# A change to a kernel

A Trainium2 kernel in raw Bass. Each change is traced through the code before it is run; then its result is given, and at the end why.

## The inputs

From the reference program:

~~~python
kernel_name = 'mk_prb_d2_jaxref_r8_2c4117'
~~~

The reference program's inputs, by name, type and shape:

~~~text
L0_attn_x: float32 [2, 1024, 128]
L0_attn_in_proj_w: float32 [512, 128]
L0_attn_conv_w: float32 [256, 1, 4]
L0_attn_conv_b: float32 [256]
L0_attn_A_log: float32 [256, 64]
L0_attn_B_w: float32 [64, 256]
L0_attn_C_w: float32 [64, 256]
L0_attn_D_param: float32 [256]
L0_attn_dt_w: float32 [256, 256]
L0_attn_dt_b: float32 [256]
L0_attn_out_proj_w: float32 [128, 256]
L0_attn_norm_w: float32 [128]
L0_ffn_router_gate: float32 [8, 128]
L0_ffn_w_gate: float32 [8, 512, 128]
L0_ffn_router_up: float32 [8, 128]
L0_ffn_w_up: float32 [8, 512, 128]
L0_ffn_router_down: float32 [8, 512]
L0_ffn_w_down: float32 [8, 128, 512]
L1_attn_Wq: float32 [16, 128, 64]
L1_attn_Wk: float32 [16, 128, 64]
L1_attn_Wv: float32 [16, 128, 64]
L1_attn_Wo: float32 [1024, 128]
L1_attn_gamma: float32 [128]
L1_attn_beta: float32 [128]
L1_ffn_w_up: float32 [512, 128]
L1_ffn_w_down: float32 [128, 512]
~~~

## The kernel

This version passes the check below. Parts that the changes do not touch are left out, as marked.

~~~python
import numpy as np
import concourse.bass as bass
from concourse import mybir
from collections import namedtuple
from contextlib import ExitStack
FP32 = mybir.dt.float32
BF16 = mybir.dt.bfloat16
U32 = mybir.dt.uint32
ALU = mybir.AluOpType
ACT = mybir.ActivationFunctionType
AX = mybir.AxisListType
P = 128
B, S, D = 2, 1024, 128
T = B * S
NT = T // P
BLK = 512
INNER, STATE, KW = 256, 64, 4
DH = INNER // P
E, FF = 8, 512
KC = FF // P
# ... lines 21 to 24 left out
UN = 16
# ... lines 26 to 33 left out
def prepare(nc, d, m, ps):
    with ExitStack() as ctx:
        sb = lambda n, s, t=FP32: ctx.enter_context(nc.sbuf_tensor(n, s, t))
        sem = lambda n: ctx.enter_context(nc.semaphore(n))
# ... lines 38 to 61 left out
        top = sb("top", [P, NT * 2, E])
        idx = sb("idx", [P, NT * 2, E], U32)
        idf = sb("idf", [P, NT * 2, 2])
        dif = sb("dif", [P, NT * 2])
        pr = sb("pr", [P, NT * 2, 2])
        oh = sb("oh", [P, 2, NT * 2, E])
        cT = sb("cT", [P, 2, P])
        ld_x, ld_w, ld_e, ld_s, ld_c = sem("ld_x"), sem("ld_w"), sem("ld_e"), sem("ld_s"), sem("ld_c")
        consts = sem("p_consts")
        rr_in, rr_sqrt = sem("rr_in"), sem("rr_sqrt")
        v = sem("p_dve")
        a = sem("p_act")
        ln_done, xn_T, tok_T = sem("ln_done"), sem("xn_T"), sem("tok_T")
        zx_mm, xc_in, xc_done, z_done = sem("zx_mm"), sem("xc_in"), sem("xc_done"), sem("z_done")
        cv_ready, mm_dt, mm_bc, sp_abs, sp_rel, sp_ln, dt_done = [sem(n) for n in (
            "cv_ready", "mm_dt", "mm_bc", "sp_abs", "sp_rel", "sp_ln", "dt_done")]
        bc_hi, bc_done, rt_mm, rt_dif, rt_exp, cb_done, cb_T, cb_cp, cb_out, pt_out, lg = [sem(n) for n in (
            "bc_hi", "bc_done", "rt_mm", "rt_dif", "rt_exp", "cb_done", "cb_T", "cb_cp", "cb_out", "pt_out", "lg")]
        block = ctx.enter_context(nc.Block())
        @block.sync
        def _(sp):
            for h in range(4):
                sp.dma_start(X[:, 4 * h:4 * h + 4, :], d.x[:, 4 * h:4 * h + 4, :]).then_inc(ld_x, 16)
            sp.dma_start(m.ident[:, :], d.ident).then_inc(ld_c, 16)
            sp.dma_start(vec[:, :], d.vec).then_inc(ld_s, 16)
            sp.dma_start(w_inT[:, :], d.w_inT).then_inc(ld_w, 16)
            sp.dma_start(w_rT[:, :], d.w_rT).then_inc(ld_w, 16)
            sp.dma_start(w_bcT[:, :, :], d.w_bcT).then_inc(ld_w, 16)
            sp.dma_start(w_dtT[:, :, :], d.w_dtT).then_inc(ld_w, 16)
            sp.dma_start(m.iota8[:, :], d.iota8).then_inc(ld_w, 16)
            sp.dma_start(m.w_rdT[:, :, :], d.w_rdT).then_inc(ld_e, 16)
            sp.dma_start(m.sel[:, :, :, :], d.sel).then_inc(ld_e, 16)
            for g in range(2):
                sp.dma_start(m.wT[g][:, :, :], (d.w_gT, d.w_uT)[g]).then_inc(ld_e, 16)
            sp.dma_start(m.w_dnT[:, :, :, :], d.w_dnT).then_inc(ld_e, 16)
            sp.wait_ge(xc_done, 4)
            sp.dma_start(m.xc_dram, xc[:, :, :]).then_inc(cb_out, 16)
# ... lines 99 to 105 stand in the diff
                    for ic in range(UNITS):
                        r0 = q * STATE + ic * UN
                        o0 = q * 48 + part * UN
# ... lines 109 to 115 stand in the diff
            nc.gpsimd.memset(XP[:, :, 0:KW - 1], 0.0).then_inc(consts, 1)
            nc.gpsimd.memset(m.zeros[:, :], 0.0)
            nc.gpsimd.memset(m.PT[:, UNITS * B * 2, :], 0.0)
        @block.scalar
        def _(act):
            own = 0
            act.wait_ge(ld_s, 16)
            A_log = vec[:, V_A:V_A + DH * STATE].rearrange("p (c n) -> p c n", c=DH)
            nc.scalar.activation(m.A[:, :, :], A_log, ACT.Exp).then_inc(a, 1)
            act.wait_ge(a, 1)
            nc.scalar.mul(m.A[:, :, :], m.A[:, :, :], -1.0).then_inc(a, 1)
            act.wait_ge(rr_in, 1)
            nc.scalar.activation(rr[:, :, :], rr[:, :, :], ACT.Sqrt).then_inc(rr_sqrt, 1)
            for blk in range(4):
                for c in range(2):
                    act.wait_ge(zx_mm, 4 * blk + c + 1)
                    b, t0 = blk // 2, (blk % 2) * BLK
                    nc.scalar.copy(XP[:, c * B + b, KW - 1 + t0:KW - 1 + t0 + BLK], ps[4 + c][:, :]).then_inc(xc_in, 1)
                for c in range(2):
                    act.wait_ge(zx_mm, 4 * blk + 2 + c + 1)
                    nc.scalar.activation(sz[:, c, blk * BLK:(blk + 1) * BLK], ps[6 + c][:, :], ACT.Silu).then_inc(z_done, 1)
# ... lines 137 to 142 left out
            nc.scalar.activation(dif[:, :], dif[:, :], ACT.Exp).then_inc(rt_exp, 1)
            i = 0
            for blk in range(4):
                act.wait_ge(mm_bc, blk + 1)
                nc.scalar.copy(bc_p[0][:, blk * BLK:(blk + 1) * BLK], ps[6 + blk % 2][:, :]).then_inc(bc_hi, 1)
                for o in range(DH):
# ... lines 149 to 154 left out
                    nc.scalar.activation(ab[:, i % 2, :], ab[:, i % 2, :], ACT.Exp, scale=-1.0).then_inc(a, 1)
                    act.wait_ge(a, 2 + own)
# ... lines 157 to 159 left out
        def _(dve):
            cnt = [0]
            def link(ins):
                cnt[0] += 1
                ins.then_inc(v, 1)
                dve.wait_ge(v, cnt[0])
# ... lines 166 to 177 left out
            nc.vector.tensor_scalar(rr[:, 1, :], rr[:, 1, :], EPS_RMS, None, ALU.add).then_inc(rr_in, 1)
# ... lines 179 to 183 left out
            for t in range(NT):
                nc.vector.tensor_scalar(XR[:, t, :], xn[:, t, :], rms[:, t:t + 1], None, ALU.mult).then_inc(ln_done, 1)
            dve.wait_ge(ld_s, 16)
            nc.vector.tensor_copy(m.Dp[:, :], vec[:, V_D:V_D + DH])
            for q in range(4):
                dve.wait_ge(xn_T, 2 * q + 1)
                nc.vector.tensor_copy(m.xnT[:, q * BLK:(q + 1) * BLK], ps[4 + 2 * (q % 2)][:, :]).then_inc(tok_T, 1)
                dve.wait_ge(xn_T, 2 * q + 2)
                nc.vector.tensor_scalar(xrT[:, q * BLK:(q + 1) * BLK], ps[5 + 2 * (q % 2)][:, :], norm_w[:, 0:1], None, ALU.mult).then_inc(tok_T, 1)
            nc.vector.tensor_tensor(m.acc[:, :, :], X[:, :, :], xn[:, :, :], ALU.add).then_inc(lg, 1)
# ... lines 194 to 199 left out
            nc.vector.tensor_tensor(dif[:, :], top[:, :, 1], top[:, :, 0], ALU.subtract).then_inc(rt_dif, 1)
# ... lines 201 to 228 left out
            nc.vector.tensor_tensor(oh[:, 0, :, :], oh[:, 0, :, :], oh[:, 1, :, :], ALU.add).then_inc(cb_done, 1)
            dve.wait_ge(cb_T, 1)
            nc.vector.tensor_copy(cT[:, :, :].rearrange("p a n -> p (a n)"), ps[3][:, 0:2 * P]).then_inc(cb_cp, 1)
            i = 0
            for blk in range(4):
                c0 = slice(blk * BLK, (blk + 1) * BLK)
                dve.wait_ge(bc_hi, blk + 1)
                link(nc.vector.tensor_tensor(res[:, blk % 2, :], ps[6 + blk % 2][:, :], bc_p[0][:, c0], ALU.subtract))
                link(nc.vector.tensor_copy(bc_p[1][:, c0], res[:, blk % 2, :]))
                nc.vector.tensor_tensor(bc_p[2][:, c0], res[:, blk % 2, :], bc_p[1][:, c0], ALU.subtract).then_inc(bc_done, 1)
                for o in range(DH):
# ... lines 240 to 242 left out
                    nc.vector.scalar_tensor_tensor(m.dt[:, o, c0], ab[:, i % 2, :], 1e-4, rl[:, i % 2, :], ALU.add, ALU.add).then_inc(dt_done, 1)
# ... lines 244 to 248 left out
        def _(pe):
# ... lines 250 to 260 left out
            for blk in range(4):
                for c in range(4):
                    if blk:
                        pe.wait_ge(xc_in if c < 2 else z_done, 2 * (blk - 1) + c % 2 + 1)
# ... lines 265 to 278 left out
            for blk in range(4):
                if blk >= 2:
                    pe.wait_ge(bc_done, blk - 1)
                for k in range(DH):
                    ins = nc.tensor.matmul(ps[6 + blk % 2][:, :], lhsT=w_bcT[:, k, :], rhs=xc[:, k, blk * BLK:(blk + 1) * BLK],
                                           start=(k == 0), stop=(k == DH - 1))
                ins.then_inc(mm_bc, 1)
                for o in range(DH):
                    if i >= 2:
                        pe.wait_ge(dt_done, i - 1)
                    for k in range(DH):
                        ins = nc.tensor.matmul(ps[4 + i % 2][:, :], lhsT=w_dtT[:, k, o * P:(o + 1) * P], rhs=xc[:, k, blk * BLK:(blk + 1) * BLK],
                                               start=(k == 0), stop=(k == DH - 1))
                    ins.then_inc(mm_dt, 1)
                    i += 1
def scan_and_experts(nc, d, m, ps):
# ... lines 295 to 312 stand in the diff
        top = sb("topd", [P, E])
        idx = sb("idxd", [P, E], U32)
        idf = sb("idfd", [P, 2])
        dif = sb("difd", [P, 1])
        edif = sb("edif", [P, 1])
        pr = sb("prd", [P, 2])
        cd = sb("cd", [P, 2, E])
# ... lines 320 to 330 stand in the diff
            with eng.Fori(0, B, 1) as b:
                cb = b * (2 * STATE)
                with eng.Fori(0, 2, 1) as tc:
                    ct = tc * STATE
                    start_block(cb, ct)
                    with eng.Fori(0, UNITS, 1) as ic:
                        body(cb, ct, ic * UN)
                    end_block(cb, ct)
# ... lines 339 to 508 stand in the diff
                if s >= 2 or not isinstance(N, int):
                    pe.wait_ge(s_Bs, N + (OFF + s - 2 + 1))
                nc.tensor.matmul(psB[s % 2][:, :], lhsT=m.sel[:, 0, s % UN, :], rhs=units(q, s), start=True, stop=True).then_inc(s_psB, 1)
# ... lines 512 to 566 stand in the diff
        sem = lambda n: ctx.enter_context(nc.semaphore(n))
        yg = sb("yg", [P, 2, DH, BLK])
        w_oT = sb("w_oT", [P, DH, D])
        y = sb("y", [P, T // BLK, 2 * BLK])
        xc = sb("xc2", [P, DH, T])
        sz = sb("sz2", [P, DH, T])
        ld = sem("y_loaded")
        y_T, y_dx, y_gated, y_mm, y_acc = [sem(n) for n in ("y_T", "y_dx", "y_gated", "y_mm", "y_acc")]
        block = ctx.enter_context(nc.Block())
        NB4 = T // BLK
        @block.sync
        def _(sp):
            sp.dma_start(w_oT[:, :, :], d.w_oT).then_inc(ld, 16)
            sp.dma_start(y[:, :, :], m.y_dram.rearrange("k p c -> p k c")).then_inc(ld, 16)
            sp.dma_start(xc[:, :, :], m.xc_dram).then_inc(ld, 16)
            sp.dma_start(sz[:, :, :], m.sz_dram).then_inc(ld, 16)
        @block.tensor
        def _(pe):
            pe.wait_ge(ld, 64)
            for i in range(NB4 + 1):
                if i < NB4:
                    for h in range(DH):
                        if i >= 2:
                            pe.wait_ge(y_dx, 2 * (i - 2) + h + 1)
                        for t in range(4):
                            ins = nc.tensor.transpose(ps[2 * (i % 2) + h][:, t * P:(t + 1) * P], y[:, i, (t * DH + h) * P:(t * DH + h + 1) * P], m.ident[:, :])
                        ins.then_inc(y_T, 1)
                if i >= 1:
                    k = i - 1
                    pe.wait_ge(y_gated, 2 * k + 2)
                    if k >= 2:
                        pe.wait_ge(y_acc, k - 1)
                    for t in range(4):
                        for h in range(DH):
                            ins = nc.tensor.matmul(ps[4 + k % 2][:, t * P:(t + 1) * P], lhsT=yg[:, k % 2, h, t * P:(t + 1) * P], rhs=w_oT[:, h, :],
                                                   start=(h == 0), stop=(h == DH - 1))
                    ins.then_inc(y_mm, 1)
        @block.vector
        def _(dve):
            dve.wait_ge(ld, 64)
            for i in range(NB4 + 1):
                if i < NB4:
                    for h in range(DH):
                        c = slice(i * BLK, (i + 1) * BLK)
                        dve.wait_ge(y_T, 2 * i + h + 1)
                        if i >= 2:
                            dve.wait_ge(y_mm, i - 1)
                        nc.vector.scalar_tensor_tensor(yg[:, i % 2, h, :], xc[:, h, c], m.Dp[:, h:h + 1], ps[2 * (i % 2) + h][:, :],
                                                       ALU.mult, ALU.add).then_inc(y_dx, 1)
                        dve.wait_ge(y_dx, 2 * i + h + 1)
                        nc.vector.tensor_tensor(yg[:, i % 2, h, :], yg[:, i % 2, h, :], sz[:, h, c], ALU.mult).then_inc(y_gated, 1)
                if i >= 1:
                    k = i - 1
                    dve.wait_ge(y_mm, k + 1)
                    a = m.accx[:, 1 + 4 * k:5 + 4 * k, :].rearrange("p t h -> p (t h)")
                    nc.vector.tensor_tensor(a, ps[4 + k % 2][:, :], a, ALU.add).then_inc(y_acc, 1)
def second_norm(nc, d, m, ps):
    with ExitStack() as ctx:
        sb = lambda n, s, t=FP32: ctx.enter_context(nc.sbuf_tensor(n, s, t))
        sem = lambda n: ctx.enter_context(nc.semaphore(n))
        st6, mv, r1 = sb("n_st6", [P, NT, 6]), sb("n_mv", [P, NT, 2]), sb("n_r", [P, NT])
        v, n_in, n_sqrt, n_done, n_mm, n_cp = [sem(n) for n in ("n_dve", "n_in", "n_sqrt", "n_done", "n_mm", "n_cp")]
        block = ctx.enter_context(nc.Block())
        @block.vector
        def _(dve):
            cnt = [0]
            def link(ins):
                cnt[0] += 1
                ins.then_inc(v, 1)
                dve.wait_ge(v, cnt[0])
# ... lines 637 to 642 left out
            nc.vector.tensor_scalar(r1[:, :], mv[:, :, 1], EPS_LN, None, ALU.add).then_inc(n_in, 1)
            dve.wait_ge(n_sqrt, 1)
            link(nc.vector.reciprocal(r1[:, :], r1[:, :]))
            for t in range(NT):
                nc.vector.tensor_scalar(m.xn2[:, t, :], m.acc[:, t, :], mv[:, t, 0:1], r1[:, t:t + 1], ALU.subtract, ALU.mult).then_inc(n_done, 1)
            for q in range(4):
                dve.wait_ge(n_mm, q + 1)
                nc.vector.tensor_copy(m.xn2T[:, q * BLK:(q + 1) * BLK], ps[q][:, :]).then_inc(n_cp, 1)
# ... lines 651 to 653 left out
        def _(act):
            act.wait_ge(n_in, 1)
            nc.scalar.activation(r1[:, :], r1[:, :], ACT.Sqrt).then_inc(n_sqrt, 1)
        @block.tensor
        def _(pe):
            for q in range(4):
                pe.wait_ge(n_done, 4 * q + 4)
                for j in range(4):
                    ins = nc.tensor.transpose(ps[q][:, j * P:(j + 1) * P], m.xn2[:, 4 * q + j, :], m.ident[:, :])
                ins.then_inc(n_mm, 1)
def attention(nc, d, m, psum):
# ... lines 665 to 673 left out
    NE, NI, NP = len(entries), len(items), len(items) // 2
# ... lines 675 to 679 left out
    with ExitStack() as ctx:
        sb = lambda n, s, t=FP32: ctx.enter_context(nc.sbuf_tensor(n, s, t))
        sem = lambda n: ctx.enter_context(nc.semaphore(n))
# ... lines 683 to 702 left out
        OFF = 8
        block = ctx.enter_context(nc.Block())
        @block.sync
        def _(sp):
            sp.dma_start(wqkv[:, :, :], d.wqkv[0]).then_inc(a_w, 16)
            sp.dma_start(wo[:, 1:HP + 1, :], d.wo).then_inc(a_ld, 16)
            sp.dma_start(identb[:, :], d.identb).then_inc(a_ld, 16)
            sp.dma_start(maskb[:, :], d.maskb).then_inc(a_ld, 16)
            with sp.Fori(0, HP, 1) as hp:
                sp.wait_ge(s_full, hp * NE + (PRO + last_w + 1))
                sp.dma_start(wqkv[:, :, :].rearrange("p a e -> p (a e)"),
                             d.wqkv.rearrange("n p a e -> n p (a e)")[bass.ds(hp + 1, 1)].rearrange("n p e -> (n p) e")).then_inc(a_w, 16)
        @block.gpsimd
        def _(pool):
            nc.gpsimd.memset(wo[:, 0, :], 0.0).then_inc(a_z, 1)
            nc.gpsimd.memset(V[:, 1, :, :], 0.0).then_inc(a_z, 1)
            nc.gpsimd.memset(Pr[:, :, :], 0.0).then_inc(a_z, 1)
            nc.gpsimd.memset(PT[:, :, :], 0.0).then_inc(a_z, 1)
            nc.gpsimd.memset(rsum[:, :], 1.0)
            nc.gpsimd.memset(rinv[:, :], 1.0).then_inc(a_z, 1)
            nc.gpsimd.memset(O[:, :, :], 0.0).then_inc(a_z, 1)
        @block.tensor
        def _(pe):
# ... lines 726 to 731 left out
            def project(base, i, e, wbase):
                _, b, w, _ = e
# ... lines 734 to 744 left out
            def scores(base, i, e):
                _, b, qt, h = e
# ... lines 747 to 757 left out
            def values(base, k):
                _, b, qt, h = items[k % NI]
# ... lines 760 to 765 left out
            def turn(base, ebase, k):
                _, b, qt, h = items[k % NI]
# ... lines 768 to 808 left out
        def _(act):
# ... lines 810 to 812 left out
            def projected(base, kbase, i, e, k):
                _, b, w, _ = e
# ... lines 815 to 848 left out
        def _(dve):
# ... lines 850 to 854 left out
            def normalise(base, pbase, k):
                _, b, qt, h = items[k % NI]
# ... lines 857 to 868 left out
            def add(pbase, p):
                _, b, qt, _ = items[(2 * p) % NI]
# ... lines 871 to 896 left out
def ternary_and_last(nc, d, m, psum):
    with ExitStack() as ctx:
        sb = lambda n, s, t=FP32: ctx.enter_context(nc.sbuf_tensor(n, s, t))
        sem = lambda n: ctx.enter_context(nc.semaphore(n))
# ... lines 901 to 906 left out
        hh = sb("t_h", [P, 3, FF])
        hT = sb("t_hT", [P, 2, KC, P])
        sq = sb("t_sq", [P, FF])
# ... lines 910 to 919 left out
        block = ctx.enter_context(nc.Block())
        @block.sync
        def _(sp):
            sp.dma_start(w[0][:, :], d.t_upT).then_inc(t_ld, 16)
            sp.dma_start(w[1][:, :], d.t_dnT).then_inc(t_ld, 16)
            sp.dma_start(cst[:, :], d.half_mean).then_inc(t_ld, 16)
            sp.dma_start(gb[:, 0, :], d.gamma.to_broadcast([P, D])).then_inc(t_ld, 16)
            sp.dma_start(gb[:, 1, :], d.beta.to_broadcast([P, D])).then_inc(t_ld, 16)
            sp.wait_ge(t_f, 1)
            sp.dma_start(m.out, m.acc).then_inc(t_out, 16)
            sp.wait_ge(t_out, 16)
        @block.tensor
        def _(pe):
# ... lines 933 to 957 left out
        def _(act):
            act.wait_ge(t_x, 1)
            nc.scalar.activation(rx[:, :], ssx[:, :], ACT.Sqrt, scale=1.0 / D).then_inc(t_xs, 1)
            act.wait_ge(l_in, 1)
            nc.scalar.activation(r1[:, :], r1[:, :], ACT.Sqrt).then_inc(l_sqrt, 1)
            act.wait_ge(t_xs, 2)
            for t in range(NT):
                act.wait_ge(t_up, t + 1)
                if t >= 3:
                    act.wait_ge(t_hT, t - 2)
                    act.wait_ge(t_sq, t - 2)
                nc.scalar.activation(hh[:, t % 3, :], ps[t % 2], ACT.Gelu, scale=rx[:, t:t + 1]).then_inc(t_gelu, 1)
            act.wait_ge(t_sq, NT)
            nc.scalar.activation(rh[:, :], ssh[:, :], ACT.Sqrt, scale=1.0 / FF).then_inc(t_sqr, 1)
        @block.vector
        def _(dve):
            cnt = [0]
            def link(ins):
                cnt[0] += 1
                ins.then_inc(t_v, 1)
                dve.wait_ge(t_v, cnt[0])
            dve.wait_ge(t_ld, 80)
            nc.vector.tensor_reduce(asum[:, 0:1], w[0][:, :], AX.X, ALU.add, apply_absolute_value=True)
            nc.vector.tensor_reduce(asum[:, 1:2], w[1][:, :], AX.X, ALU.add, apply_absolute_value=True).then_inc(t_as, 1)
# ... lines 982 to 1000 left out
            nc.vector.tensor_scalar(r1[:, :], mv[:, :, 1], EPS_LN2, None, ALU.add).then_inc(l_in, 1)
            dve.wait_ge(t_xs, 1)
            link(nc.vector.tensor_scalar(rx[:, :], rx[:, :], EPS_T, None, ALU.add))
            nc.vector.reciprocal(rx[:, :], rx[:, :]).then_inc(t_xs, 1)
# ... lines 1005 to 1010 left out
            for t in range(NT + 1):
# ... lines 1012 to 1017 left out
                if t < NT:
# ... lines 1019 to 1021 left out
                    nc.vector.tensor_tensor_reduce(out=sq[:, :], in0=hh[:, t % 3, :], in1=hh[:, t % 3, :], scale=1.0, scalar=0.0,
                                                   op0=ALU.mult, op1=ALU.add, accum_out=ssh[:, t:t + 1]).then_inc(t_sq, 1)
# ... lines 1024 to 1037 left out
def both_layers(nc, d, out, stage=3):
    with ExitStack() as ctx:
        sb = lambda n, s, t=FP32: ctx.enter_context(nc.sbuf_tensor(n, s, t))
# ... lines 1041 to 1044 left out
        m.ident = sb("ident", [P, P])
        m.accx = sb("accx", [P, NT + 1, D])
        m.acc = m.accx[:, 1:NT + 1, :]
        m.one = sb("one", [P, 1])
        m.iota8 = sb("iota8", [P, E])
        with ExitStack() as c1:
            sb = lambda n, s, t=FP32: c1.enter_context(nc.sbuf_tensor(n, s, t))
            dram = lambda n, s: nc.dram_tensor(n, s, FP32, kind="Internal").ap()
            m.Dp = sb("Dp", [P, DH])
            with ExitStack() as c2:
                sb = lambda n, s, t=FP32: c2.enter_context(nc.sbuf_tensor(n, s, t))
                m.A = sb("A", [P, DH, STATE])
                m.dt = sb("dt", [P, DH, T])
                m.u_mem = sb("u", [P, DH * B * (KW - 1 + S)])
                m.u = m.u_mem[:, 0:DH * T].rearrange("p (h t) -> p h t", h=DH)
                m.PT = sb("PT", [P, UNITS * B * 2 + 1, BLK], BF16)
                m.sel = sb("sel", [96, 2, UN, P], BF16)
                m.zeros = sb("zeros", [P, BLK], BF16)
                m.xnT = sb("xnT", [P, T])
                m.wT = [sb("w_gT", [P, E, FF]), sb("w_uT", [P, E, FF])]
                m.w_dnT = sb("w_dnT", [P, KC, E, D])
# ... lines 1066 to 1072 stand in the diff
        m.xn2 = ctx.enter_context(nc.sbuf_tensor("xn2", [P, NT, D], FP32))
        m.xn2T = ctx.enter_context(nc.sbuf_tensor("xn2T", [P, T], FP32))
        m.yatt = ctx.enter_context(nc.sbuf_tensor("yatt", [P, NT, D], FP32))
        second_norm(nc, d, m, ps)
        attention(nc, d, m, psum)
        ternary_and_last(nc, d, m, psum)
def layout(i):
    bf16 = mybir.dt.np(BF16)
    c = np.ascontiguousarray
    half = lambda w: w.reshape(DH, P, -1).transpose(1, 0, 2)
    o = {}
    o["x"] = c(i["L0_attn_x"].reshape(NT, P, D).transpose(1, 0, 2))
    o["vec"] = c(np.concatenate([i["L0_attn_norm_w"].reshape(P, 1), half(i["L0_attn_conv_b"].reshape(INNER, 1)).reshape(P, -1),
                                 half(i["L0_attn_dt_b"].reshape(INNER, 1)).reshape(P, -1), half(i["L0_attn_D_param"].reshape(INNER, 1)).reshape(P, -1),
                                 half(i["L0_attn_conv_w"].reshape(INNER, KW)).reshape(P, -1), half(i["L0_attn_A_log"]).reshape(P, -1)], axis=1))
    o["w_inT"] = c(i["L0_attn_in_proj_w"].T)
    o["w_bcT"] = c(half(np.concatenate([i["L0_attn_B_w"], i["L0_attn_C_w"]], axis=0).T))
    o["w_dtT"] = c(half(i["L0_attn_dt_w"].T))
    o["w_oT"] = c(half(i["L0_attn_out_proj_w"].T))
# ... lines 1092 to 1127 left out
~~~

## The check

Each version is built for the chip and then run in the instruction-level simulator with its race detector on. The run must end, and the outputs must be finite and agree with the reference within bounds. A version can fail by a data race, a semaphore race, a deadlock, NaN or inf, wrong values, a read of memory that it has not written, or a refusal by the build. The simulator fills memory that was never written with NaN and refuses most reads of bytes that still belong to an earlier tile.

## Change 1, to the kernel above

~~~diff
--- before.py
+++ after.py
@@ -99,7 +99,8 @@
             sp.wait_ge(z_done, 8)
             sp.dma_start(m.sz_dram, sz[:, :, :]).then_inc(cb_out, 16)
             sp.wait_ge(cb_cp, 1)
-            sp.dma_start(m.comb_dram.rearrange("(g t) e n -> (t e) g n", g=2), cT[:, :, :]).then_inc(cb_out, 16)
+            sp.dma_start(m.comb_dram[0:NT].rearrange("(g t) e n -> (t e) g n", g=2), cT[:, :, :]).then_inc(cb_out, 16)
+            sp.dma_start(m.comb_dram[NT], cT[0:2 * E, 0, :]).then_inc(cb_out, 16)
             sp.wait_ge(bc_done, 4)
             for q in range(2):
                 for part in range(3):
@@ -109,7 +110,7 @@
                         sp.dma_start(m.PT[o0:o0 + UN, ic:UNITS * B * 2:UNITS, :],
                                      bc_p[part][r0:r0 + UN, :].rearrange("p (k t) -> p k t", t=BLK)).then_inc(pt_out, 16)
             sp.wait_ge(pt_out, 16 * 6 * UNITS)
-            sp.wait_ge(cb_out, 48)
+            sp.wait_ge(cb_out, 64)
             sp.wait_ge(ld_e, 80)
         @block.gpsimd
         def _(pool):
@@ -295,18 +296,20 @@
     with ExitStack() as ctx:
         sb = lambda n, s, t=FP32: ctx.enter_context(nc.sbuf_tensor(n, s, t))
         sem = lambda n: ctx.enter_context(nc.semaphore(n))
-        RA, RD, RH, RB = 4, 2, 2, 2
+        RA, RD, RH, RB = 4, 4, 4, 2
+        AHEAD = 3
         Bs = sb("Bs", [P, RB, BLK])
         dA = sb("dA", [P, RA, DH, BLK])
         dBx = sb("dBx", [P, RD, DH, BLK])
-        hh = sb("hh", [P, 2, DH, BLK])
+        hh = dBx
         hC = sb("hC", [P, RH, DH, BLK])
         carry = sb("carry", [P, STATE, DH])
         cbb = sb("cbb", [P, 2 * E, P])
         xs = sb("xs", [P, 2 * E, P])
         yb = sb("yb", [P, 2, BLK])
-        sg = sb("sg", [P, FF])
-        gg = sb("gg", [P, FF])
+        act_mem = sb("gate_act", [P, 2, FF])
+        sg, gg = act_mem[:, 0, :], act_mem[:, 1, :]
+        eo = act_mem[:, :, :].rearrange("p a n -> p (a n)")
         inter = sb("inter", [P, FF])
         interT = sb("interT", [P, KC, P])
         Ld = sb("Ld", [P, E])
@@ -320,11 +323,11 @@
         psB, psC, psY, G, U = ps[0:2], ps[2:4], ps[4:6], ps[6], ps[7]
         s_psB, s_Bs, s_dA, s_dBx, s_psC, s_scan, s_hC, s_y, s_carry = [sem(n) for n in (
             "psB_full", "Bs_full", "dA_full", "dBx_full", "psC_full", "scanned", "hC_full", "y_added", "carried")]
-        s_open, s_yout, s_cbb, s_xs, s_gate, s_up, s_tanh, s_gg, s_int, s_intT, s_intE, s_lg, s_lgc, s_dif, s_exp, s_dn0, s_dn1, s_cmb, s_q = [
-            sem(n) for n in ("y_open", "y_out", "cbb_full", "xs_full", "gate_done", "up_done", "tanh_done", "gg_done",
+        s_cbb, s_xs, s_gate, s_up, s_tanh, s_gg, s_int, s_intT, s_intE, s_lg, s_lgc, s_dif, s_exp, s_dn0, s_dn1, s_cd, s_cmb, s_sum, s_out, s_q = [
+            sem(n) for n in ("cbb_full", "xs_full", "gate_done", "up_done", "tanh_done", "gg_done",
                              "inter_done", "interT_mm", "interT_done", "logits_mm", "logits_out", "dif_done", "exp_done", "down0", "down1",
-                             "combined", "dve_own")]
-        s_zero, s_yst, s_at = sem("carry_zero"), sem("y_stored"), sem("reached")
+                             "weights_done", "weighted", "summed", "tile_out", "dve_own")]
+        s_zero, s_yst, s_at, s_yout, s_init = sem("carry_zero"), sem("y_stored"), sem("reached"), sem("y_out"), sem("first_set")
         OFF = 4
         block = ctx.enter_context(nc.Block())
         def loops(eng, body, start_block, end_block):
@@ -339,170 +342,207 @@
         nothing = lambda cb, ct: None
         @block.sync
         def _(sp):
-            with sp.Fori(0, NT, 1) as q:
-                sp.wait_ge(s_xs, OFF + q)
+            rows = m.comb_dram.rearrange("t e n -> t (e n)")
+            sp.dma_start(cbb[:, :, :].rearrange("p e n -> p (e n)"), rows[0:1, :].to_broadcast([P, 2 * E * P])).then_inc(s_cbb, 16)
+            def body(cb, ct, n0):
+                q = (cb + ct + n0) // UN
+                sp.wait_ge(s_xs, 2 * q + 2)
                 sp.dma_start(cbb[:, :, :].rearrange("p e n -> p (e n)"),
-                             m.comb_dram.rearrange("t e n -> t (e n)")[bass.ds(q, 1), :].to_broadcast([P, 2 * E * P])).then_inc(s_cbb, 16)
+                             rows[bass.ds(q + 1, 1), :].to_broadcast([P, 2 * E * P])).then_inc(s_cbb, 16)
+            def end_block(cb, ct):
+                blk = (cb + ct) // STATE
+                sp.wait_ge(s_yout, blk + 1)
+                sp.dma_start(m.y_dram[bass.ds(blk, 1), :, :].rearrange("a p c -> p (a c)"), yb[:, :, :].rearrange("p j c -> p (j c)")).then_inc(s_yst, 16)
+            loops(sp, body, nothing, end_block)
+            sp.wait_ge(s_yst, 16 * (2 * B + 1))
+            sp.wait_ge(s_cbb, 16 * (NT + 1))
         @block.scalar
         def _(act):
             act.sem_inc(s_Bs, OFF)
-            act.sem_inc(s_exp, 1)
-            act.sem_inc(s_yst, 16)
             act.sem_inc(s_dA, OFF)
+            def copy_B(N, s):
+                act.wait_ge(s_psB, N + (s + 1))
+                act.wait_ge(s_dBx, N + (OFF + s - RB + 1))
+                nc.scalar.copy(Bs[:, s % RB, :], psB[s % 2][:, :]).then_inc(s_Bs, 1)
+            def turned(q):
+                act.wait_ge(s_intT, q + 1)
+                nc.scalar.copy(interT[:, :, :].rearrange("p k n -> p (k n)"), G[:, :]).then_inc(s_intE, 1)
+            def exp_dif(q):
+                act.wait_ge(s_dif, q + 1)
+                nc.scalar.activation(edif[:, :], dif[:, :], ACT.Exp).then_inc(s_exp, 1)
+            def weigh(q, half):
+                if half:
+                    act.wait_ge(s_cd, q + 1)
+                act.wait_ge((s_dn0, s_dn1)[half], q + 1)
+                for j in range(4):
+                    e = 4 * half + j
+                    ins = nc.scalar.mul(eo[:, e * P:(e + 1) * P], (U, G)[half][:, j * P:(j + 1) * P], cd[:, 0, e:e + 1])
+                ins.then_inc(s_cmb, 1)
             def body(cb, ct, n0):
                 N = cb + ct + n0
                 t0 = (cb + ct) * 8
                 q = N // UN
                 for s in range(UN):
-                    act.wait_ge(s_psB, N + (s + 1))
-                    act.wait_ge(s_dBx, N + (OFF + s - RB + 1))
-                    nc.scalar.copy(Bs[:, s % RB, :], psB[s % 2][:, :]).then_inc(s_Bs, 1)
+                    copy_B(N, s)
                     act.wait_ge(s_scan, N + (OFF + s - RA + 1))
                     nc.scalar.activation(dA[:, s % RA, 0, :], m.dt[:, 0, bass.ds(t0, BLK)], ACT.Exp, scale=m.A[:, 0, bass.ds(n0 + s, 1)])
                     nc.scalar.activation(dA[:, s % RA, 1, :], m.dt[:, 1, bass.ds(t0, BLK)], ACT.Exp, scale=m.A[:, 1, bass.ds(n0 + s, 1)]).then_inc(s_dA, 1)
+                    if s == 2:
+                        turned(q)
+                    if s == 5:
+                        exp_dif(q)
+                    if s == 7:
+                        weigh(q, 1)
                     if s == 8:
-                        act.wait_ge(s_gate, q + 1)
-                        nc.scalar.activation(sg[:, :], G[:, :], ACT.Tanh, scale=0.5).then_inc(s_tanh, 1)
+                        weigh(q, 0)
                     if s == 13:
-                        act.wait_ge(s_intT, q + 1)
-                        nc.scalar.copy(interT[:, :, :].rearrange("p k n -> p (k n)"), G[:, :]).then_inc(s_intE, 1)
-                    if s == 15:
-                        act.wait_ge(s_dif, q + 1)
-                        nc.scalar.activation(edif[:, :], dif[:, :], ACT.Exp).then_inc(s_exp, 1)
-            def end_block(cb, ct):
-                blk = (cb + ct) // STATE
-                act.wait_ge(s_y, cb + ct + (OFF + STATE))
-                act.wait_ge(s_yst, blk * 16 + 16)
-                for j in range(2):
-                    ins = nc.scalar.copy(yb[:, j, :], psY[j][:, :])
-                ins.then_inc(s_yout, 1)
-                act.wait_ge(s_yout, blk + 1)
-                act.dma_start(m.y_dram[bass.ds(blk, 1), :, :].rearrange("a p c -> p (a c)"), yb[:, :, :].rearrange("p j c -> p (j c)")).then_inc(s_yst, 16)
-            loops(act, body, nothing, end_block)
-            act.wait_ge(s_yst, 16 * (2 * B + 1))
+                        act.wait_ge(s_gate, q + 2)
+                        act.wait_ge(s_out, q + 1)
+                        nc.scalar.activation(sg, G[:, :], ACT.Tanh, scale=0.5).then_inc(s_tanh, 1)
+            loops(act, body, nothing, nothing)
+            copy_B(B * 2 * STATE, 0)
+            turned(NT)
+            exp_dif(NT)
+            weigh(NT, 1)
+            weigh(NT, 0)
         @block.gpsimd
         def _(pool):
+            nc.gpsimd.memset(inter[:, :], 0.0).then_inc(s_int, 1)
+            nc.gpsimd.memset(m.accx[:, 0, :], 0.0).then_inc(s_init, 1)
+            pool.wait_ge(s_init, 1)
             pool.sem_inc(s_dBx, OFF)
-            def body(cb, ct, n0):
-                N = cb + ct + n0
-                t0 = (cb + ct) * 8
-                for s in range(UN):
-                    pool.wait_ge(s_Bs, N + (OFF + s + 1))
-                    pool.wait_ge(s_scan, N + (OFF + s - RD + 1))
-                    pool.sem_inc(s_at, 1)
-                    nc.gpsimd.tensor_tensor(dBx[:, s % RD, :, :], m.u[:, :, bass.ds(t0, BLK)],
-                                            Bs[:, s % RB, :].unsqueeze(1).to_broadcast([P, DH, BLK]), ALU.mult).then_inc(s_dBx, 1)
-            loops(pool, body, nothing, nothing)
-        @block.vector
-        def _(dve):
-            nc.vector.memset(edif[:, :], 0.0)
-            nc.vector.memset(idf[:, :], 0.0)
-            nc.vector.memset(m.accx[:, 0, :], 0.0).then_inc(s_carry, 1)
-            dve.wait_ge(s_carry, 1)
-            dve.sem_inc(s_scan, OFF)
-            dve.sem_inc(s_hC, OFF)
-            dve.sem_inc(s_xs, OFF)
-            dve.sem_inc(s_cmb, OFF)
-            own = [0]
-            def link(ins, q):
-                own[0] += 1
-                ins.then_inc(s_q, 1)
-                dve.wait_ge(s_q, q + own[0])
-            def combine(qc, q):
-                link(nc.vector.tensor_scalar(pr[:, 0:1], edif[:, :], 1.0, None, ALU.add), qc)
-                link(nc.vector.reciprocal(pr[:, 0:1], pr[:, 0:1]), qc)
-                link(nc.vector.tensor_tensor(pr[:, 1:2], pr[:, 0:1], edif[:, :], ALU.mult), qc)
-                nc.vector.tensor_scalar(cd[:, 0, :], m.iota8[:, :], idf[:, 0:1], pr[:, 0:1], ALU.is_equal, ALU.mult)
-                link(nc.vector.tensor_scalar(cd[:, 1, :], m.iota8[:, :], idf[:, 1:2], pr[:, 1:2], ALU.is_equal, ALU.mult), qc)
-                link(nc.vector.tensor_tensor(cd[:, 0, :], cd[:, 0, :], cd[:, 1, :], ALU.add), qc)
-            def add_half(qc, q, half):
+            def add_up(q, sq):
+                pool.wait_ge(s_cmb, 2 * q + 2)
+                n = E * P
+                for step in range(3):
+                    n //= 2
+                    if step:
+                        pool.wait_ge(s_sum, sq + step)
+                    nc.gpsimd.tensor_tensor(eo[:, 0:n], eo[:, 0:n], eo[:, n:2 * n], ALU.add).then_inc(s_sum, 1)
+                pool.wait_ge(s_sum, sq + 3)
+                pool.sem_inc(s_at, 1)
                 a = m.accx[:, bass.ds(q, 1), :].rearrange("p a h -> p (a h)") if not isinstance(q, int) else m.accx[:, q, :]
-                src = (U, G)[half]
-                for j in range(4):
-                    ins = nc.vector.scalar_tensor_tensor(a, src[:, j * P:(j + 1) * P], cd[:, 0, 4 * half + j:4 * half + j + 1],
-                                                         a, ALU.mult, ALU.add)
-                    if j < 3:
-                        link(ins, qc)
-                ins.then_inc(s_cmb, 1)
-            def scan_step(N, t0, n0, s):
-                dve.wait_ge(s_dA, N + (OFF + s + 1))
-                dve.wait_ge(s_dBx, N + (OFF + s + 1))
-                dve.wait_ge(s_carry, N + (s + 1))
-                for h in range(DH):
-                    ins = nc.vector.tensor_tensor_scan(hh[:, s % 2, h, :], dA[:, s % RA, h, :], dBx[:, s % RD, h, :],
-                                                       carry[:, bass.ds(n0 + s, 1), h], ALU.mult, ALU.add)
-                ins.then_inc(s_scan, 1)
-                dve.wait_ge(s_scan, N + (OFF + s + 1))
-                nc.vector.tensor_scalar(carry[:, bass.ds(n0 + s, 1), :].rearrange("p n h -> p (n h)"), hh[:, s % 2, :, BLK - 1], 1.0, None, ALU.mult).then_inc(s_carry, 1)
-                dve.wait_ge(s_psC, N + (s + 1))
-                dve.wait_ge(s_y, N + (OFF + s - RH + 1))
-                nc.vector.tensor_tensor(hC[:, s % RH, :, :], hh[:, s % 2, :, :],
-                                        psC[s % 2][:, :].unsqueeze(1).to_broadcast([P, DH, BLK]), ALU.mult).then_inc(s_hC, 1)
+                nc.gpsimd.tensor_tensor(a, a, eo[:, 0:P], ALU.add).then_inc(s_out, 1)
             def body(cb, ct, n0):
                 N = cb + ct + n0
                 t0 = (cb + ct) * 8
                 q = N // UN
-                qc = q * 14
-                own[0] = 0
                 for s in range(UN):
-                    scan_step(N, t0, n0, s)
-                    if s == 0:
-                        dve.wait_ge(s_exp, q + 1)
-                        combine(qc, q)
-                        dve.wait_ge(s_dn1, q + 1)
-                        add_half(qc, q, 1)
-                    if s == 1:
-                        dve.wait_ge(s_dn0, q + 1)
-                        dve.wait_ge(s_cmb, q * 2 + (OFF + 1))
-                        add_half(qc, q, 0)
-                    if s == 2:
-                        dve.wait_ge(s_cbb, q * 16 + 16)
-                        dve.wait_ge(s_up, q + 1)
-                        nc.vector.tensor_tensor(xs[:, :, :], cbb[:, :, :],
-                                                m.xnT[:, bass.ds(N * 8, P)].unsqueeze(1).to_broadcast([P, 2 * E, P]), ALU.mult).then_inc(s_xs, 1)
-                    if s == 9:
+                    pool.wait_ge(s_Bs, N + (OFF + s + 1))
+                    pool.wait_ge(s_hC, N + (OFF + s - RD + 1))
+                    pool.sem_inc(s_at, 1)
+                    nc.gpsimd.tensor_tensor(dBx[:, s % RD, :, :], m.u[:, :, bass.ds(t0, BLK)],
+                                            Bs[:, s % RB, :].unsqueeze(1).to_broadcast([P, DH, BLK]), ALU.mult).then_inc(s_dBx, 1)
+                    if s in (3, 6):
+                        gu = s // 6
+                        pool.wait_ge(s_cbb, q * 16 + 16)
+                        pool.wait_ge((s_gate, s_up)[gu], q + 1)
+                        pool.sem_inc(s_at, 1)
+                        nc.gpsimd.tensor_tensor(xs[:, gu * E:(gu + 1) * E, :], cbb[:, gu * E:(gu + 1) * E, :],
+                                                m.xnT[:, bass.ds(N * 8, P)].unsqueeze(1).to_broadcast([P, E, P]), ALU.mult).then_inc(s_xs, 1)
+                    if s == 10:
+                        add_up(q, 3 * q)
+            loops(pool, body, nothing, nothing)
+            add_up(NT, 3 * NT)
+        @block.vector
+        def _(dve):
+            dve.sem_inc(s_scan, OFF)
+            dve.sem_inc(s_hC, OFF)
+            dve.sem_inc(s_yst, 16)
+            OWN = 7
+            def link(ins):
+                ins.then_inc(s_q, 1)
+            def router(q, step):
+                own = q * OWN
+                if step == 0:
+                    dve.wait_ge(s_lg, q + 1)
+                    nc.vector.tensor_copy(Ld[:, :], G[:, 0:E]).then_inc(s_lgc, 1)
+                if step == 1:
+                    dve.wait_ge(s_init, 1)
+                    dve.wait_ge(s_lgc, q + 1)
+                    link(nc.vector.max(top[:, :], Ld[:, :]))
+                if step == 2:
+                    dve.wait_ge(s_q, own + 1)
+                    nc.vector.tensor_tensor(dif[:, :], top[:, 1:2], top[:, 0:1], ALU.subtract).then_inc(s_dif, 1)
+                    link(nc.vector.max_index(idx[:, :], top[:, :], Ld[:, :]))
+                if step == 3:
+                    dve.wait_ge(s_q, own + 2)
+                    link(nc.vector.tensor_copy(idf[:, :], idx[:, 0:2]))
+                if step == 4:
+                    dve.wait_ge(s_exp, q + 1)
+                    link(nc.vector.tensor_scalar(pr[:, 0:1], edif[:, :], 1.0, None, ALU.add))
+                if step == 5:
+                    dve.wait_ge(s_q, own + 4)
+                    link(nc.vector.reciprocal(pr[:, 0:1], pr[:, 0:1]))
+                    dve.wait_ge(s_q, own + 5)
+                    link(nc.vector.tensor_tensor(pr[:, 1:2], pr[:, 0:1], edif[:, :], ALU.mult))
+                if step == 6:
+                    nc.vector.tensor_scalar(cd[:, 0, :], m.iota8[:, :], idf[:, 0:1], pr[:, 0:1], ALU.is_equal, ALU.mult)
+                    dve.wait_ge(s_q, own + 6)
+                    link(nc.vector.tensor_scalar(cd[:, 1, :], m.iota8[:, :], idf[:, 1:2], pr[:, 1:2], ALU.is_equal, ALU.mult))
+                if step == 7:
+                    dve.wait_ge(s_q, own + 7)
+                    nc.vector.tensor_tensor(cd[:, 0, :], cd[:, 0, :], cd[:, 1, :], ALU.add).then_inc(s_cd, 1)
+            def times_C(N, s):
+                dve.wait_ge(s_psC, N + (s + 1))
+                dve.wait_ge(s_y, N + (OFF + s - RH + 1))
+                nc.vector.tensor_tensor(hC[:, s % RH, :, :], hh[:, s % RD, :, :],
+                                        psC[s % 2][:, :].unsqueeze(1).to_broadcast([P, DH, BLK]), ALU.mult).then_inc(s_hC, 1)
+            def body(cb, ct, n0):
+                N = cb + ct + n0
+                q = N // UN
+                for s in range(UN):
+                    dve.wait_ge(s_dA, N + (OFF + s + 1))
+                    dve.wait_ge(s_dBx, N + (OFF + s + 1))
+                    for h in range(DH):
+                        ins = nc.vector.tensor_tensor_scan(hh[:, s % RD, h, :], dA[:, s % RA, h, :], dBx[:, s % RD, h, :],
+                                                           carry[:, bass.ds(n0 + s, 1), h], ALU.mult, ALU.add)
+                    ins.then_inc(s_scan, 1)
+                    if 2 <= s < 6:
+                        router(q, 2 * s - 4)
+                    if s:
+                        times_C(N, s - 1)
+                    if 2 <= s < 6:
+                        router(q, 2 * s - 3)
+                    if s == 12:
                         dve.wait_ge(s_tanh, q + 1)
-                        nc.vector.scalar_tensor_tensor(gg[:, :], sg[:, :], 1.0, G[:, :], ALU.add, ALU.mult).then_inc(s_gg, 1)
-                    if s == 12:
+                        nc.vector.scalar_tensor_tensor(gg, sg, 1.0, G[:, :], ALU.add, ALU.mult).then_inc(s_gg, 1)
+                    if s == 15:
                         dve.wait_ge(s_gg, q + 1)
                         dve.wait_ge(s_up, q + 2)
-                        nc.vector.scalar_tensor_tensor(inter[:, :], gg[:, :], 0.5, U[:, :], ALU.mult, ALU.mult).then_inc(s_int, 1)
-                    if s == 14:
-                        dve.wait_ge(s_lg, q + 1)
-                        nc.vector.tensor_copy(Ld[:, :], G[:, 0:E]).then_inc(s_lgc, 1)
-                        dve.wait_ge(s_lgc, 1)
-                        dve.wait_ge(s_lgc, q + 1)
-                        link(nc.vector.max(top[:, :], Ld[:, :]), qc)
-                        nc.vector.tensor_tensor(dif[:, :], top[:, 1:2], top[:, 0:1], ALU.subtract).then_inc(s_dif, 1)
-                        link(nc.vector.max_index(idx[:, :], top[:, :], Ld[:, :]), qc)
-                        link(nc.vector.tensor_copy(idf[:, :], idx[:, 0:2]), qc)
+                        nc.vector.scalar_tensor_tensor(inter[:, :], gg, 0.5, U[:, :], ALU.mult, ALU.mult).then_inc(s_int, 1)
+                    dve.wait_ge(s_scan, N + (OFF + s + 1))
+                    nc.vector.tensor_scalar(carry[:, bass.ds(n0 + s, 1), :].rearrange("p n h -> p (n h)"), hh[:, s % RD, :, BLK - 1],
+                                            1.0, None, ALU.mult).then_inc(s_carry, 1)
+                times_C(N, UN - 1)
             with dve.Fori(0, B, 1) as b:
                 cb = b * (2 * STATE)
-                dve.wait_ge(s_carry, cb + 1)
                 nc.vector.memset(carry[:, :, :], 0.0).then_inc(s_zero, 1)
-                dve.wait_ge(s_zero, b + 1)
-                dve.sem_inc(s_at, 1)
                 with dve.Fori(0, 2, 1) as tc:
+                    ct = tc * STATE
+                    dve.wait_ge(s_zero, b + 1)
+                    dve.wait_ge(s_carry, cb + ct)
+                    dve.sem_inc(s_at, 1)
                     with dve.Fori(0, UNITS, 1) as ic:
-                        body(cb, tc * STATE, ic * UN)
-            own[0] = 0
-            dve.wait_ge(s_exp, NT + 1)
-            combine(NT * 14, NT)
-            dve.wait_ge(s_dn1, NT + 1)
-            add_half(NT * 14, NT, 1)
-            dve.wait_ge(s_dn0, NT + 1)
-            dve.wait_ge(s_cmb, NT * 2 + OFF + 1)
-            add_half(NT * 14, NT, 0)
+                        body(cb, ct, ic * UN)
+                    blk = (cb + ct) // STATE
+                    dve.wait_ge(s_y, cb + ct + (OFF + STATE))
+                    dve.wait_ge(s_yst, blk * 16 + 16)
+                    for j in range(2):
+                        ins = nc.vector.tensor_copy(yb[:, j, :], psY[j][:, :])
+                    ins.then_inc(s_yout, 1)
+            for step in range(8):
+                router(NT, step)
         @block.tensor
         def _(pe):
             pe.sem_inc(s_y, OFF)
-            for bank, done in ((U, s_dn0), (G, s_dn1)):
-                nc.tensor.matmul(bank[:, :], lhsT=m.zeros[:, 0:P], rhs=m.zeros[:, :], start=True, stop=True).then_inc(done, 1)
+            pe.sem_inc(s_gate, 1)
+            pe.sem_inc(s_up, 1)
             gate = [(0, e) for e in range(E)]
             up = [(1, e) for e in range(E)]
-            plan = {3: gate[0:2], 4: gate[2:3], 5: gate[3:5], 6: gate[5:6], 7: gate[6:8],
-                    8: up[0:2], 9: up[2:4], 10: up[4:6], 11: up[6:8]}
-            down = {13: [(0, 0), (0, 1)], 14: [(0, 2), (0, 3), (1, 0)], 15: [(1, 1), (1, 2), (1, 3)]}
+            plan = {6: gate[0:2], 7: gate[2:4], 8: gate[4:6], 9: gate[6:8],
+                    10: up[0:2], 11: up[2:4], 12: up[4:5], 13: up[5:7], 14: up[7:8]}
+            down = {1: [(0, 0), (0, 1)], 2: [(0, 2), (0, 3)], 3: [(1, 0), (1, 1)], 4: [(1, 2), (1, 3)]}
             def units(q, s):
                 return m.PT[0:96, bass.ds(q + s // UN, 1), :].rearrange("p a t -> p (a t)")
             def bcast_B(N, q, s):
@@ -512,55 +552,64 @@
             def bcast_C(N, q, s):
                 pe.wait_ge(s_hC, N + (OFF + s - 2 + 1))
                 nc.tensor.matmul(psC[s % 2][:, :], lhsT=m.sel[:, 1, s % UN, :], rhs=units(q, s), start=True, stop=True).then_inc(s_psC, 1)
+            def add_y(N, s):
+                pe.wait_ge(s_hC, N + (OFF + s + 1))
+                for t in range(4):
+                    for h in range(DH):
+                        j = t * DH + h
+                        ins = nc.tensor.matmul(psY[j // 4][:, (j % 4) * P:(j % 4 + 1) * P], lhsT=hC[:, s % RH, h, t * P:(t + 1) * P],
+                                               rhs=m.ident[:, :], is_transpose=True, start=False, stop=False, skip_group_check=True)
+                ins.then_inc(s_y, 1)
+            def inter_T(q):
+                pe.wait_ge(s_int, q + 1)
+                for k in range(KC):
+                    ins = nc.tensor.transpose(G[:, k * P:(k + 1) * P], inter[:, k * P:(k + 1) * P], m.ident[:, :])
+                ins.then_inc(s_intT, 1)
+            def down_products(q, s):
+                if s == 1:
+                    pe.wait_ge(s_intE, q + 1)
+                    for k in range(KC):
+                        ins = nc.tensor.matmul(G[:, 0:E], lhsT=interT[:, k, :], rhs=m.w_rdT[:, k, :], start=(k == 0), stop=(k == KC - 1))
+                    ins.then_inc(s_lg, 1)
+                for half, k in down.get(s, []):
+                    if half and k == 0:
+                        pe.wait_ge(s_lgc, q + 1)
+                    ins = nc.tensor.matmul((U, G)[half][:, :], lhsT=interT[:, k, :],
+                                           rhs=m.w_dnT[:, k, 4 * half:4 * half + 4, :].rearrange("p e h -> p (e h)"),
+                                           start=(k == 0), stop=(k == KC - 1))
+                    if k == KC - 1:
+                        ins.then_inc((s_dn0, s_dn1)[half], 1)
             def body(cb, ct, n0):
                 N = cb + ct + n0
                 q = N // UN
-                for s in range(UN + 1):
-                    if s < UN:
-                        bcast_B(N, q, s + 2)
-                        bcast_C(N, q, s + 1)
-                    if s == 3:
-                        pe.wait_ge(s_xs, q + (OFF + 1))
-                        pe.wait_ge(s_cmb, q * 2 + (OFF + 2))
+                for s in range(UN):
+                    bcast_B(N, q, s + AHEAD)
+                    if s == 0:
+                        inter_T(q)
+                    down_products(q, s)
                     for gu, e in plan.get(s, []):
+                        if e == 0:
+                            pe.wait_ge(s_xs, 2 * q + (1 + gu))
+                            pe.wait_ge(s_cmb, 2 * q + (1 + gu))
                         ins = nc.tensor.matmul((G, U)[gu][:, :], lhsT=xs[:, gu * E + e, :], rhs=m.wT[gu][:, e, :], start=(e == 0), stop=(e == E - 1))
                         if e == E - 1:
                             ins.then_inc((s_gate, s_up)[gu], 1)
-                    if s == 13:
-                        pe.wait_ge(s_int, q + 1)
-                        for k in range(KC):
-                            ins = nc.tensor.transpose(G[:, k * P:(k + 1) * P], inter[:, k * P:(k + 1) * P], m.ident[:, :])
-                        ins.then_inc(s_intT, 1)
-                        pe.wait_ge(s_intE, q + 1)
-                        for k in range(KC):
-                            ins = nc.tensor.matmul(G[:, 0:E], lhsT=interT[:, k, :], rhs=m.w_rdT[:, k, :], start=(k == 0), stop=(k == KC - 1))
-                        ins.then_inc(s_lg, 1)
-                    for half, k in down.get(s, []):
-                        if half and k == 0:
-                            pe.wait_ge(s_lgc, q + 1)
-                        ins = nc.tensor.matmul((U, G)[half][:, :], lhsT=interT[:, k, :],
-                                               rhs=m.w_dnT[:, k, 4 * half:4 * half + 4, :].rearrange("p e h -> p (e h)"),
-                                               start=(k == 0), stop=(k == KC - 1))
-                        if k == KC - 1:
-                            ins.then_inc((s_dn0, s_dn1)[half], 1)
+                    bcast_C(N, q, s + 1)
                     if s:
-                        pe.wait_ge(s_hC, N + (OFF + s))
-                        for t in range(4):
-                            for h in range(DH):
-                                j = t * DH + h
-                                ins = nc.tensor.matmul(psY[j // 4][:, (j % 4) * P:(j % 4 + 1) * P], lhsT=hC[:, (s - 1) % RH, h, t * P:(t + 1) * P],
-                                                       rhs=m.ident[:, :], is_transpose=True, start=False, stop=False, skip_group_check=True)
-                        ins.then_inc(s_y, 1)
+                        add_y(N, s - 1)
+                add_y(N, UN - 1)
             def start_block(cb, ct):
                 for j in range(2):
                     nc.tensor.matmul(psY[j][:, :], lhsT=m.zeros[:, 0:P], rhs=m.zeros[:, :], start=True, stop=False, skip_group_check=True)
             def end_block(cb, ct):
                 pe.wait_ge(s_yout, (cb + ct) // STATE + 1)
-            pe.sem_inc(s_up, 1)
-            bcast_B(0, 0, 0)
-            bcast_B(0, 0, 1)
+            for s in range(AHEAD):
+                bcast_B(0, 0, s)
             bcast_C(0, 0, 0)
             loops(pe, body, start_block, end_block)
+            inter_T(NT)
+            for s in range(1, 5):
+                down_products(NT, s)
 def gate_and_project(nc, d, m, ps):
     with ExitStack() as ctx:
         sb = lambda n, s, t=FP32: ctx.enter_context(nc.sbuf_tensor(n, s, t))
@@ -1066,7 +1115,7 @@
                 m.w_rdT = sb("w_rdT", [P, KC, E])
                 m.xc_dram, m.sz_dram = dram("xc_dram", (P, DH, T)), dram("sz_dram", (P, DH, T))
                 m.y_dram = dram("y_dram", (T // BLK, P, 2 * BLK))
-                m.comb_dram = dram("comb_dram", (NT, 2 * E, P))
+                m.comb_dram = dram("comb_dram", (NT + 1, 2 * E, P))
                 prepare(nc, d, m, ps)
                 scan_and_experts(nc, d, m, ps)
             gate_and_project(nc, d, m, ps)
~~~

### Trace

1. Hunks in order.
 - `prepare`: `comb_dram` store limited to `[0:NT]`, a second store of `cT[0:2 * E, 0, :]` to row NT, `cb_out` wait 48 to 64.
 - Buffers: RD and RH become 4, AHEAD=3, `hh = dBx`; `sg`, `gg`, `eo` share `act_mem`.
 - Semaphores: `s_open` dropped; `s_cd`, `s_sum`, `s_out`, `s_init` added.
 - sync: takes the `cbb` prefetch one tile ahead and the `yb` store.
 - ACT: `turned`, `exp_dif`, `weigh`, tanh at s=13.
 - Pool: `inter` and `accx[0]` memsets, `xs` products, `add_up`.
 - DVE: router in eight steps, `times_C` one step late, psY copy.
 - PE: down products at s=1..4, gate 6..9, up 10..14.
 - `comb_dram` grows to NT+1 rows.

2. Does row NT have a writer before its read? The last sync trip has q=15 and reads `rows[16]`. It is written by the new store, shape [16,128] on both sides, and the four `cb_out` DMAs (xc, sz, two comb) make 64. The values are never used: no Pool trip reads the 17th load. The final wait 16*17 matches one initial load plus 16.

3. Space. Bytes per partition, persistent: ident 512, accx 8704, A 512, dt 16384, u 16432, PT 17408, sel 8192, zeros 1024, xnT 8192, wT 32768, w_dnT 16384, w_rdT 128, small 44: 126684. Scan: Bs 4096, dA, dBx, hC 16384 each, carry 512, cbb 8192, xs 8192, yb 4096, act_mem 4096, inter 2048, interT 2048, small about 184: 82616. The total 209300 lies under 208 KiB = 212992, which the Trainium skill's SBUF page gives as about the usable size. Padding of the small tensors costs a few hundred bytes. Lines 1041 to 1044 are left out. It fits, with about 3.6 KiB spare.

4. In-place scan: `hh[:, s % RD]` overwrites `dBx[:, s % RD]` element by element. When may Pool refill the slot? For step s+4 it waits `s_hC` at N+4+s+1, so hC(s) is complete. DVE issues carry(s), the other reader, before `times_C(s)`, and the skill states VectorE is strict FIFO. At s=15 the carry also precedes `times_C(N, UN - 1)`. `times_C(s)` reads the scan only after the `s_scan` wait placed before carry(s). Closed.

5. Carry: the per-step `s_carry` wait is gone. Scan n0+s reads a slot written one tc earlier; `dve.wait_ge(s_carry, cb + ct)` demands 0, 64, 128, 192, exactly the copies already issued. At b=1 the memset has no `s_carry` wait before it. The preceding `s_y` wait needs hC of the last step, issued after the last carry copy on the same FIFO, so old accesses are finished.

6. Tile q=0 is a dummy. `inter` is zeroed with `s_int` = 1, so `inter_T(0)` waits 1. Could DVE's `s_int` increment satisfy that wait? DVE's first needs `s_up` >= 2, which PE supplies at s=14, after `inter_T(0)`. Ordered. Logits are 0, the products 0, and row 0 of `accx` is zeroed under `s_init`. `edif` and `idf` lost their memsets; `edif` is now written by `exp_dif(0)` before step 4, and `idf` by step 3 before step 6.

7. Router counts: links are max 1, max_index 2, idf 3, pr 4, reciprocal 5, product 6, cd1 7; OWN=7. Step 6 reads `idf` and pr0 after own+5 was waited, cd1 after own+6, the sum after own+7. The unlinked cd0 write precedes the linked cd1 on the FIFO. Final q=16 uses own=112 = 16*7. `cd` is rewritten only after `s_exp` q+2, which ACT issues after both `weigh` halves of q.

8. Banks G and U. `inter_T` writes G after `s_int`, hence after DVE's G and U reads. Logits follow `s_intE`; down half 1 follows `s_lgc`; gate follows `s_cmb` 2q+1, and ACT runs half 1 (G) first; up follows 2q+2. Tanh follows `s_gate` q+2, where the initial 1 plus q+1 products agrees. DVE reads G only after tanh. No bank is shared at one moment.

9. The overlay `eo` = sg+gg, 1024 columns = E*P. `weigh` writes at s=7, 8; `add_up` at Pool s=10 waits `s_cmb` 2q+2, folds 512, 256, 128 with waits 3q+1, 3q+2, 3q+3, and signals `s_out`. Tanh waits `s_out` q+1, gg follows tanh. The next `weigh` follows `s_int`, hence `inter`, which read gg. All Pool operands are in SBUF.

10. Deadlock at the early crossing, unit start. PE s=1 stops on `s_intE` from ACT s=2. ACT there needs psB 2 (issued ahead), dBx 0 and old scans; all are free. DVE s=2 waits `s_lg` from PE s=1, issued before PE's `add_y(0)`, whose hC(0) DVE made at s=1. DVE s=4 waits `s_exp` from ACT s=5, which needs psB 5 (PE s=2), dBx 3 and scan 1. None of these needs DVE past s=3.

11. Middle: PE s=6 waits `s_cmb` from ACT s=7; psB 7 was issued at PE s=4. `s_cd` comes at DVE s=5, needing psC 4 (PE s=3). PE s=10 waits ACT s=8, with psB 8 from PE s=5. DVE s=12 waits tanh from ACT s=13, which needs psB 13 (first thing in PE s=10), gate done at PE s=9, dBx 11 (hC 7) and scan 9. Pool's s=10 stop needs only ACT s=8. No cycle.

12. Last: PE s=15 issues `bcast_B(18)`, needing copy 16. On the last unit that is copy 256, made by `copy_B(B * 2 * STATE, 0)`: it needs `s_psB` 257 (PE s=13) and `s_dBx` 259, that is 255 products. PT row 16 is the zeroed one. `bcast_C(16)` needs hC 14, which DVE makes before `inter`. DVE's block end waits `s_y` for all 64 steps, PE finishes them, then waits `s_yout`; `start_block` reopens psY only after that.

13. `s_yst` is raised by DVE's 16 and by DMAs. DMA 0 needs `s_yout` 1, itself after DVE's first wait, and each following wait needs the full total; the final 80 is 16*5. `cbb` reload waits `s_xs` 2q+2, both Pool reads. `xs` halves wait the preceding gate or up product (q+1 with the initial 1). All are single-source or ordered.

14. Operand questions: `nc.scalar.mul` takes a `[P,1]` operand; the Trainium skill's ScalarE page allows a per-partition scale, though whether the `mul` builder accepts one is not printed. `2 * q` puts the integer on the left of a register product, also unseen in printed passing code. Neither shows a refusal.

15. Weighing: no data, count or cycle fault was found. The riskiest access is Pool refilling the slot that holds `hh`, closed by `pool.wait_ge(s_hC, N + (OFF + s - RD + 1))` with DVE's order of carry before `times_C`. The remaining doubt is the narrow space margin and builder details. The forecast is a pass.

Verdict before the run: it passes the check (chance of passing: 80 in 100).

### Result

The version passed the check.

## Why change 1 passed

A near version deadlocked:

~~~text
DeadlockException: Deadlock detected!
simulate(): machine quiescent with 8 timeline(s) still parked — deadlock:
  Core 0: DVE waits for SP, SP waits for DVE.
  The program has branches, so an instruction said to be still to come may never run.
  Core 0: DVE is stuck at I-1860 (TensorCopy, kernel.py:531): y_stored (Sem165) is 0 and must be >= 16. SP I-742 (DMACopy, kernel.py:355) would add 16, but comes 1 instruction after I-5003, where SP is stuck.
  Core 0: SP is stuck at I-5003 (FusedRegOps, just before kernel.py:355): y_out (Sem167) is 0 and must be >= 1. DVE I-1861 (TensorCopy, kernel.py:531) would add 1, but comes 1 instruction after I-1860, where DVE is stuck.
[cut]
~~~

From that version to this one:

~~~diff
--- before.py
+++ after.py
@@ -449,4 +449,5 @@
             dve.sem_inc(s_scan, OFF)
             dve.sem_inc(s_hC, OFF)
+            dve.sem_inc(s_yst, 16)
             OWN = 7
             def link(ins):
~~~

The near version breaks at the handover of `yb` between DVE and sync. DVE copies psY into `yb` only after `dve.wait_ge(s_yst, blk * 16 + 16)`, and sync stores `yb` only after `sp.wait_ge(s_yout, blk + 1)`. At blk 0 the wait asks for 16 before any store has run, so something must supply the first 16. `dve.sem_inc(s_yst, 16)` does: blk 0 meets 16, blk 1 meets 32 after the first store, blk 3 meets 64 after the third. The closing `sp.wait_ge(s_yst, 16 * (2 * B + 1))` is 80, that is 16 plus four stores.

The change deletes ACT's `act.sem_inc(s_yst, 16)` together with ACT's copy and store, so the increment has to be supplied again; here DVE supplies it.

The near version differs by that one line. Its message shows DVE at I-1860 with `y_stored` 0 against 16; SP's I-742 would add 16, but SP stands at I-5003 waiting for `y_out`, which DVE's I-1861, just behind I-1860, would raise. That is the two-engine cycle the line removes. The rule comes from the code's own counts and the message.

On a chip. No chip run of this version is shown, and a pass in the simulator leaves that open.

The trace in hindsight. The forecast was right. Step 13 decided it: it names "DVE's 16" and recounts 80 as 16*5, the line whose loss the near run shows. Step 4 also holds: slot s is refilled by s+4 after `s_hC` reaches N+s+5, with OFF already 4. Step 12 holds at "PE s=15 issues `bcast_B(18)`, needing copy 16": the wait is N + OFF + 18 - 2 + 1 = N + 21, which with the initial 4 asks for 17 copies, through index 16; that is the copy it names, number 257 overall on the last unit, so "copy 256", like "copy 16", is a zero-based index. Step 8 is false at "DVE reads G only after tanh": the router's step 0 also copies `G[:, 0:E]`, after `s_lg` and with no tanh of that trip before it; `s_lgc` guards that read, so the conclusion stands. The pass settles the operand doubts of step 14 and the space margin of step 3, whose sum rested partly on left-out lines.

To carry over. When a store and the copy that feeds it move to other engines, check that the initial semaphore increment deleted with the old block reappears, and recount the first and final waits against it.
